# A change to a kernel

A Trainium2 kernel in raw Bass. Each change is traced through the code before it is run; then its result is given, and at the end why.

## The inputs

From the reference program:

~~~python
kernel_name = 'mk_seq_preln_d2_jaxref_r8_9f075a'
~~~

The reference program's inputs, by name, type and shape:

~~~text
L0_attn_x: float32 [1, 1024, 512]
L0_attn_Wqkv: float32 [512, 384]
L0_attn_bqkv: float32 [384]
L0_attn_Wo: float32 [128, 512]
L0_attn_bo: float32 [512]
L0_ffn_w1: float32 [1792, 512]
L0_ffn_mean_w1: float32 [1792, 512]
L0_ffn_w2: float32 [512, 1792]
L0_ffn_mean_w2: float32 [512, 1792]
L0_ffn_w3: float32 [1792, 512]
L0_ffn_mean_w3: float32 [1792, 512]
L1_attn_q_a_w: float32 [512, 192]
L1_attn_q_a_norm_w: float32 [192]
L1_attn_q_b_w: float32 [192, 6144]
L1_attn_kv_a_w: float32 [512, 128]
L1_attn_kv_a_norm_w: float32 [64]
L1_attn_kv_b_w: float32 [64, 8192]
L1_attn_o_w: float32 [4096, 512]
L1_attn_idx_wq_w: float32 [512, 2048]
L1_attn_idx_wk_w: float32 [512, 128]
L1_attn_idx_weights_w: float32 [512, 16]
L1_ffn_lora_A: float32 [8, 16, 512]
L1_ffn_lora_B: float32 [8, 512, 16]
L1_ffn_W: float32 [512, 512]
L1_ffn_bias: float32 [512]
L1_ffn_lora_weights: float32 [8]
~~~

## The kernel

This version passes the check below. Parts that the changes do not touch are left out, as marked.

~~~python
from contextlib import ExitStack
import numpy as np
import concourse.bass as bass
from concourse import mybir
F32 = mybir.dt.float32
F32R = mybir.dt.float32r
BF16 = mybir.dt.bfloat16
I8 = mybir.dt.int8
ALU = mybir.AluOpType
ACT = mybir.ActivationFunctionType
AXX = mybir.AxisListType.X
P = 128
S = 1024
HID = 512
NT = S // P
# ... lines 16 to 19 left out
HEADS, NOPE, ROPE, VD = 32, 128, 64, 128
QKD = NOPE + ROPE
QR, KR = 192, 64
IDXH, IDXD, TOPK = 16, 128, 128
PAIRS = HEADS // 2
LATW = QR + KR + ROPE + IDXH
# ... lines 26 to 28 left out
FUTURE = -3.0e38
TAKEN = -3.3e38
WCHUNKS = 2 * NI + 16
TRI = [P * (t * (t + 1) // 2) for t in range(NT + 1)]
def ds(start, size):
    return bass.ds(start, size)
# ... lines 35 to 66 stand in the diff
    for _c in range(1 if _i % NT < 4 else 2):
        GROUPS[_i].append((_c, sum(map(len, GROUPS))))
NG = sum(map(len, GROUPS))
def build(nc, x_in, wqkv, bqkv, wo, bo, w1, m1, w2, m2, w3, m3, qa, qan, qb, kva, kvan, kvb, ow,
          iwq, iwk, iww, lA, lB, lW, lbias, lcoef, cos_q, sin_q, cos_k, sin_k, out,
          wq_d, wuvo_d):
    ctx = ExitStack()
    with ctx:
        def sem(name):
            return ctx.enter_context(nc.semaphore(name))
        def sbin(scope, name, shape, dt=F32):
            return scope.enter_context(nc.sbuf_tensor(name, shape, dt))
# ... lines 79 to 81 left out
        xn_h = sb("xn_h", [P, NK, S], F32R)
        xn_l = sb("xn_l", [P, NK, S], F32R)
        ident = sb("ident", [P, P])
# ... lines 85 to 93 left out
        ps = ctx.enter_context(nc.psum_tensor("ps", [P, 8, 512], F32))
# ... lines 95 to 131 left out
        latT_h = sbin(l_scope, "latT_h", [P, 4, S], F32R)
        latT_l = sbin(l_scope, "latT_l", [P, 4, S], F32R)
        v3 = sbin(l_scope, "v3", [P, NT, 3 * KR], F32R)
        mbias = sbin(l_scope, "mbias", [P, TRI[NT]], BF16)
        cosq = sbin(l_scope, "cosq", [P, S])
        sinq = sbin(l_scope, "sinq", [P, S])
# ... lines 138 to 142 left out
        iqT_l = sbin(i_scope, "iqT_l", [P, S], F32R)
# ... lines 144 to 146 left out
        relu = sbin(i_scope, "relu", [P, 2, S])
# ... lines 148 to 153 left out
        norm_bc = sbin(t_scope, "norm_bc", [P, QR + KR])
# ... lines 155 to 163 left out
        kvb_raw = sbin(r_scope, "kvb_raw", [KR, 512])
        ow_raw = sbin(r_scope, "ow_raw", [P, 2, HID])
        qbT = sbin(r_scope, "qbT", [P, 2, QR])
        kvbT = sbin(r_scope, "kvbT", [P, 4, KR])
        pr_out = sbin(r_scope, "pr_out", [P, 256 + 512])
        pq = [sbin(r_scope, f"pq{m}", [P, 2, 384], F32R) for m in range(2)]
        pu = [sbin(r_scope, f"pu{m}", [P, HID], F32R) for m in range(2)]
        r_scope.close()
        i_scope.close()
        h_scope = ExitStack()
        wq_h = sbin(h_scope, "wq_h", [P, 2, 384], F32R)
        wq_l = sbin(h_scope, "wq_l", [P, 2, 384], F32R)
# ... lines 176 to 183 stand in the diff
        pTa_l = sbin(h_scope, "pTa_l", [P, 4, 512], F32R)
        ol_half = sbin(h_scope, "ol_half", [P, 512])
        ol_f = sbin(h_scope, "ol_f", [P, 512])
        ol_h = sbin(h_scope, "ol_h", [P, S], F32R)
        ol_l = sbin(h_scope, "ol_l", [P, S], F32R)
        h_scope.close()
# ... lines 190 to 202 left out
        def sems(prefix, names):
            return [sem(prefix + n) for n in names.split()]
# ... lines 205 to 218 left out
        hd_ldq, hd_ldu, hd_q, hd_rm, hd_rot = sems("hd_", "ldq ldu q rm rot")
        hd_qhi, hd_qlo, hd_qalo = sems("hd_", "qhi qlo qalo")
        hd_s, hd_max, hd_exp, hd_rec, hd_p, hd_tr, hd_hi, hd_lo = sems("hd_", "s max exp rec p tr hi lo")
        hd_o, hd_ocp, hd_of, hd_ohi, hd_olo = sems("hd_", "o ocp of ohi olo")
        hd_y, hd_x, hd_wz = sems("hd_", "y x wz")
# ... lines 224 to 228 left out
        def wait_apart(e, s, value):
            e.wait_ge(s, value)
            e.sem_inc(passed, 1)
        def f(ap):
            return ap.bitcast(F32)
        def mm3(pe, dst, lh, ll, rh, rl, start, stop):
            pe.matmul(dst, lh, rl, start=start, stop=False)
            pe.matmul(dst, ll, rh, start=False, stop=False)
            return pe.matmul(dst, lh, rh, start=False, stop=stop)
        def tile(t):
            return slice(t * P, (t + 1) * P)
# ... lines 240 to 249 left out
        def _(sp):
# ... lines 251 to 278 left out
            for k in range(NK):
                sp.dma_start(wlat_raw[:, k, 0:QR], qa[tile(k), :]).then_inc(ld_l, 16)
                sp.dma_start(wlat_raw[:, k, QR:QR + KR + ROPE], kva[tile(k), :]).then_inc(ld_l, 16)
                sp.dma_start(wlat_raw[:, k, QR + KR + ROPE:LATW], iww[tile(k), :]).then_inc(ld_l, 16)
            sp.dma_start(norm_bc[:, 0:QR], row(qan, QR)).then_inc(ld_l, 16)
            sp.dma_start(norm_bc[:, QR:QR + KR], row(kvan, KR)).then_inc(ld_l, 16)
            sp.dma_start(cosk[:], cos_k).then_inc(ld_l, 16)
            sp.dma_start(sink[:], sin_k).then_inc(ld_l, 16)
            sp.dma_start(cosq[:], cos_q).then_inc(ld_l, 16)
            sp.dma_start(sinq[:], sin_q).then_inc(ld_l, 16)
# ... lines 289 to 303 left out
            def load_wq(pair):
                for m, dst in enumerate((wq_h, wq_l)):
                    sp.dma_start(f(dst[:, 0, :]), wq_d[m, 0:P, ds(pair * 384, 384)]).then_inc(hd_ldq, 16)
                    sp.dma_start(f(dst[0:QR - P, 1, :]), wq_d[m, P:QR, ds(pair * 384, 384)]).then_inc(hd_ldq, 16)
            def load_wuvo(pair):
                for m, dst in enumerate((wuvo_h, wuvo_l)):
                    sp.dma_start(f(dst[:]), wuvo_d[m, ds(pair * P, P), :]).then_inc(hd_ldu, 16)
            load_wq(0)
            load_wuvo(0)
            with sp.Fori(1, PAIRS) as j:
                wait_apart(sp, hd_q, 6 * j)
                load_wq(j)
                wait_apart(sp, hd_y, NT * j + 1)
# ... lines 317 to 331 left out
        def _(pool):
# ... lines 333 to 338 left out
            for chunk in range(WCHUNKS):
# ... lines 340 to 342 left out
                pool.tensor_tensor(slot, slot, base[m][:, s * width:(s + 1) * width], ALU.subtract).then_inc(wt_d, 1)
# ... lines 344 to 349 left out
            def split_index():
                pool.tensor_copy(iwq_h[:], iwq_raw[:])
                pool.drain()
                pool.tensor_tensor(iwq_l[:], iwq_raw[:], f(iwq_h[:]), ALU.subtract).then_inc(ix_w, 1)
# ... lines 354 to 367 left out
            with pool.Fori(0, PAIRS) as j:
                wait_apart(pool, pr_ldq, 48 * j + 48)
                wait_apart(pool, pr_st, 96 * j + 1)
                for k, r in ((0, slice(0, P)), (1, rem)):
# ... lines 372 to 376 left out
                    for a in range(2):
                        src = raw[:, 1 - a, NOPE:QKD]
                        c = slice(P + a * ROPE, P + (a + 1) * ROPE)
                        pool.tensor_tensor(pq[1][r, k, c], src, f(pq[0][r, k, c]), ALU.subtract)
# ... lines 381 to 392 left out
                pool.tensor_tensor(pq[1][:, 0, 0:P], pr_out[:, 0:P], f(pq[0][:, 0, 0:P]), ALU.subtract)
                pool.tensor_tensor(pu[1][:], pr_out[:, 256:768], f(pu[0][:]), ALU.subtract)
                pool.drain()
                pool.tensor_copy(pq[0][rem, 1, 0:P], pr_out[rem, P:256])
                pool.drain()
                pool.tensor_tensor(pq[1][rem, 1, 0:P], pr_out[rem, P:256], f(pq[0][rem, 1, 0:P]), ALU.subtract)
                pool.drain().then_inc(pr_sp, 1)
            meet(pool, 3)
# ... lines 401 to 434 stand in the diff
            COPY = ACT.Copy
            def sqrt(k, n):
                act.wait_ge(rs_v, k + 1)
                act.activation(rs_sqrt[:, 0:n], rs_var[:, 0:n], ACT.Sqrt).then_inc(rs_s, 1)
            def norm_hi(l):
                for t in range(NT):
                    act.wait_ge(ln_tr, NT * l + t + 1)
                    act.activation(xn_h[:, :, tile(t)], ps[:, t % 2, :].rearrange("p (k s) -> p k s", k=NK),
                                   COPY).then_inc(ln_hi, 1)
# ... lines 444 to 461 left out
            for kind, i in ATT_ORDER:
                if kind == "S":
# ... lines 464 to 469 left out
                elif kind == "T":
                    for c in range(2):
                        act.wait_ge(at_tr, 2 * i + c + 1)
                        act.activation(pTx_h[:, 4 * c:4 * c + 4, tile(i % 4)],
                                       ps[:, 4 + c, :].rearrange("p (k s) -> p k s", k=4), COPY).then_inc(at_hi, 1)
                elif kind == "O":
                    act.wait_ge(at_o, i + 1)
                    act.activation(oT_h[:], ps[:, 6, :], COPY).then_inc(at_ohi, 1)
# ... lines 478 to 483 left out
            def weight_hi(g, par, k):
                act.wait_ge(ff_tr, 3 * g + k + 1)
                act.activation(wc_h[:, par, k, :], ps[:, 6 + (3 * par + k) % 2, :], COPY).then_inc(ff_hi, 1)
            with act.Fori(0, 2) as half:
                for k in range(3):
                    weight_hi(half * NI, 0, k)
                def step(s, par, last=False):
# ... lines 491 to 498 left out
                    act.activation(hT_h[:, par, :], hf[:], COPY).then_inc(ff_hhi, 1)
# ... lines 500 to 509 left out
            for t in range(NT):
                act.wait_ge(lt_mm, t + 1)
                act.activation(lat[:, t, :], ps[:, 2 + t % 2, 0:LATW], COPY).then_inc(lt_ev, 1)
            sqrt(3, 16)
            for t in range(NT):
                act.wait_ge(lt_tr, t + 1)
                src = ps[:, 4 + t % 2, :]
                act.activation(latT_h[:, 0, tile(t)], src[:, 0:P], COPY)
                act.activation(latT_h[0:QR - P, 1, tile(t)], ps[0:QR - P, 4 + t % 2, P:2 * P], COPY)
                act.activation(latT_h[:, 2:4, tile(t)], src[:, 2 * P:4 * P].rearrange("p (k s) -> p k s", k=2), COPY)
                act.drain().then_inc(lt_hi, 1)
            for b in range(2):
                act.wait_ge(ix_q, b + 1)
                act.activation(ikT_h[:, b * 512:(b + 1) * 512], ps[:, b, :], COPY).then_inc(ix_qhi, 1)
            with act.Fori(0, IDXH) as n:
                for b in range(2):
                    act.wait_ge(ix_q, 2 * n + b + 3)
                    act.activation(iqT_h[:, b * 512:(b + 1) * 512], ps[:, b, :], COPY).then_inc(ix_qhi, 1)
# ... lines 528 to 533 left out
            with act.Fori(0, PAIRS) as j:
                act.wait_ge(pr_t, 2 * j + 2)
                act.activation(kvbT[:].rearrange("p a n -> p (a n)"), ps[:, 0, 0:4 * KR], COPY).then_inc(pr_tev, 1)
                act.wait_ge(pr_t, 2 * j + 3)
                act.activation(qbT[:].rearrange("p a n -> p (a n)"), ps[:, 1, 0:2 * QR], COPY).then_inc(pr_tev, 1)
                act.wait_ge(pr_mm, j + 2)
                act.wait_ge(pr_sp, j + 1)
                act.activation(pr_out[:, 0:P], ps[:, 6, 0:P], COPY, scale=-float(QKD) ** -0.5)
                act.activation(pr_out[0:QR - P, P:256], ps[0:QR - P, 6, P:256], COPY,
                               scale=-float(QKD) ** -0.5)
                act.activation(pr_out[:, 256:768], ps[:, 7, :], COPY)
                act.drain().then_inc(pr_ev, 1)
                wait_apart(act, pr_sp, j + 2)
                for m in range(2):
                    act.dma_start(wq_d[m, 0:P, ds(j * 384, 384)], f(pq[m][:, 0, :])).then_inc(pr_st, 16)
                    act.dma_start(wq_d[m, P:QR, ds(j * 384, 384)], f(pq[m][0:QR - P, 1, :])).then_inc(pr_st, 16)
# ... lines 550 to 570 stand in the diff
                    elif kind == "T":
                        t = i % NT
# ... lines 573 to 604 stand in the diff
            act.wait_ge(en_tb, 1)
            act.wait_ge(en_c, 1)
            act.activation(lBT[:], ps[:, 0, :], ACT.Identity, scale=lc2_col[:]).then_inc(en_bt, 1)
            for k in range(NK):
                act.wait_ge(en_tw, k + 1)
                act.activation(lWT[:, k, :], ps[:, 1 + k, :], COPY).then_inc(en_wt, 1)
        @block.vector
        def _(dve):
# ... lines 613 to 616 left out
            dve.drain().then_inc(hd_lo, 2)
            dve.drain().then_inc(hd_of, 1)
            dve.drain().then_inc(hd_x, NT)
            def rsqrt(k, n):
# ... lines 621 to 623 left out
                dve.reciprocal(r, rs_sqrt[:, 0:n])
                dve.drain()
                dve.tensor_tensor(q, r, r, ALU.mult)
                dve.drain()
                dve.tensor_tensor(q, q, v, ALU.mult)
                dve.drain()
                dve.tensor_scalar(q, q, -0.5, 1.5, ALU.mult, ALU.add)
                dve.drain()
                dve.tensor_tensor(r, r, q, ALU.mult)
                dve.drain()
            def split(hi, lo, src):
                dve.tensor_copy(hi, src)
                dve.drain()
                return dve.tensor_tensor(lo, src, f(hi), ALU.subtract)
            def norm(l, k):
# ... lines 639 to 648 left out
                def lo(t):
                    dve.wait_ge(ln_hi, NT * l + t + 1)
                    dve.tensor_tensor(xn_l[:, :, tile(t)], ps[:, t % 2, :].rearrange("p (k s) -> p k s", k=NK),
                                      f(xn_h[:, :, tile(t)]), ALU.subtract).then_inc(ln_lo, 1)
                for t in range(NT):
                    if t >= 2:
                        dve.wait_ge(ln_tr, NT * l + t - 1)
                    dve.tensor_scalar(xn_t[:, t % 2, :], xt(t), mv[:, t, 0:1], rs_out[:, t:t + 1],
                                      ALU.subtract, ALU.mult).then_inc(ln_xn, 1)
# ... lines 658 to 683 left out
            for kind, i in ATT_ORDER:
# ... lines 685 to 690 left out
                elif kind == "T":
                    for c in range(2):
                        dve.wait_ge(at_hi, 2 * i + c + 1)
                        dst = (slice(None), slice(4 * c, 4 * c + 4), tile(i % 4))
                        dve.tensor_tensor(pTx_l[dst], ps[:, 4 + c, :].rearrange("p (k s) -> p k s", k=4),
                                          f(pTx_h[dst]), ALU.subtract).then_inc(at_lo, 1)
                elif kind == "O":
                    dve.wait_ge(at_ohi, i + 1)
                    dve.tensor_tensor(oT_l[:], ps[:, 6, :], f(oT_h[:]), ALU.subtract).then_inc(at_ot, 1)
                    dve.reciprocal(sm0[:, 3 * NT + 4 * i:3 * NT + 4 * i + 4], sm0[:, 2 * NT + 4 * i:2 * NT + 4 * i + 4])
                    dve.drain()
                else:
                    dve.wait_ge(at_y, i + 1)
                    dve.scalar_tensor_tensor(xt(i), ps[:, 7, :], sm0[:, 3 * NT + i:3 * NT + i + 1], xt(i),
                                             ALU.mult, ALU.add).then_inc(at_x, 1)
# ... lines 706 to 713 left out
            def effective(s, k):
# ... lines 715 to 721 left out
                dve.scalar_tensor_tensor(dst, sg, coef[:, k:k + 1], bs, ALU.mult, ALU.add).then_inc(ff_we, 1)
            def weight_lo(g, par, k):
                dve.wait_ge(ff_hi, 3 * g + k + 1)
                dve.tensor_tensor(wc_l[:, par, k, :], ps[:, 6 + (3 * par + k) % 2, :], f(wc_h[:, par, k, :]),
                                  ALU.subtract).then_inc(ff_lo, 1)
            with dve.Fori(0, 2) as half:
# ... lines 728 to 732 left out
                def step(s, par, ahead=True, last=False):
# ... lines 734 to 740 left out
                    dve.tensor_tensor(hf[:], ps[:, 5, :], silu[:], ALU.mult).then_inc(ff_mul, 1)
                    dve.drain()
                    dve.wait_ge(ff_hhi, g + 1)
                    dve.tensor_tensor(hT_l[:, par, :], hf[:], f(hT_h[:, par, :]), ALU.subtract).then_inc(ff_h, 1)
# ... lines 745 to 754 left out
                for i in range(4):
                    xs = x[:, ds((half * 4 + i) * HID, HID)]
                    dve.wait_ge(ff_y, 4 * half + i + 1)
                    dve.tensor_tensor(xs, xs, ps[:, i, :], ALU.add).then_inc(ff_x, 1)
# ... lines 759 to 801 left out
            for t in range(NT):
                dve.wait_ge(lt_hi, t + 1)
                src = ps[:, 4 + t % 2, :]
                dve.tensor_tensor(latT_l[:, 0, tile(t)], src[:, 0:P], f(latT_h[:, 0, tile(t)]), ALU.subtract)
                dve.tensor_tensor(latT_l[0:QR - P, 1, tile(t)], ps[0:QR - P, 4 + t % 2, P:2 * P],
                                  f(latT_h[0:QR - P, 1, tile(t)]), ALU.subtract)
                dve.tensor_tensor(latT_l[:, 2:4, tile(t)], src[:, 2 * P:4 * P].rearrange("p (k s) -> p k s", k=2),
                                  f(latT_h[:, 2:4, tile(t)]), ALU.subtract)
                dve.drain().then_inc(lt_lo, 1)
            def index_lo(hi, lo, b, count):
                c = slice(512 * b, 512 * b + 512)
                dve.wait_ge(ix_qhi, count)
                dve.tensor_tensor(lo[:, c], ps[:, b, :], f(hi[:, c]), ALU.subtract).then_inc(ix_qlo, 1)
            for b in range(2):
                index_lo(ikT_h, ikT_l, b, b + 1)
            with dve.Fori(0, IDXH) as n:
# ... lines 818 to 820 left out
                for t in range(1, NT):
# ... lines 822 to 824 left out
                    dve.scalar_tensor_tensor(at, relu[:, t % 2, 0:w], iw[:, t, ds(n, 1)], at, ALU.mult, ALU.add)\
                        .then_inc(ix_acc, 1)
                dve.drain()
            for t in range(1, NT):
                at = acc[:, TRI[t] - P:TRI[t + 1] - P]
                dve.wait_ge(ix_mask, t + 1)
                with dve.Fori(0, TOPK // 8):
                    dve.max(top8[:], at)
                    dve.drain()
                    dve.match_replace(at, top8[:], at, TAKEN)
# ... lines 835 to 911 stand in the diff
            dve.tensor_scalar(lc2_col[:], lc_col[:], LORA_SCALE, None, ALU.mult).then_inc(en_c, 1)
            for t in range(NT):
                dve.tensor_tensor(xt(t), xt(t), row_bc[:], ALU.add)
            for k in range(NK):
                dve.wait_ge(en_wt, k + 1)
                dve.wait_ge(en_mm, k + 1)
                dve.tensor_tensor(wfin_f[:, k, :], ps[:, (5, 6, 7, 0)[k], :], lWT[:, k, :], ALU.add)
                dve.drain()
                split(wfin_h[:, k, :], wfin_l[:, k, :], wfin_f[:, k, :])
                dve.drain().then_inc(en_w, 1)
            for t in range(NT):
                dve.wait_ge(en_y, t + 1)
                dve.tensor_tensor(xt(t), xt(t), ps[:, 1 + t % 2, :], ALU.add).then_inc(en_o, 1)
        @block.tensor
        def _(pe):
# ... lines 927 to 933 left out
            pe.drain().then_inc(hd_y, 1)
            pe.wait_ge(consts, 1)
            def norm_tr(l):
                for t in range(NT):
# ... lines 938 to 940 left out
                    for k in range(NK):
                        last = pe.transpose(ps[:, t % 2, tile(k)], xn_t[:, t % 2, tile(k)], ident[:])
# ... lines 943 to 997 left out
            with pe.Fori(0, 2) as half:
# ... lines 999 to 1005 left out
                def project(g, par, k, done):
# ... lines 1007 to 1010 left out
                    last.then_inc(done, 1)
# ... lines 1012 to 1019 left out
                def step(s, par, before="run", last=False):
# ... lines 1021 to 1063 left out
            for t in range(NT):
# ... lines 1065 to 1070 left out
                pe.transpose(ps[:, b, 3 * P:4 * P], latn[:, t, QR + KR:QR + KR + P], ident[:]).then_inc(lt_tr, 1)
            pe.wait_ge(lt_lo, NT)
            with pe.Fori(0, IDXH) as n:
                pe.wait_ge(ix_qlo, 2 * n + 2)
                index_project(n + 2)
                for t in range(1, NT):
# ... lines 1077 to 1079 left out
                    for b in range(1 if t < 4 else 2):
                        c = slice(512 * b, min(w, 512 * b + 512))
                        last = mm3(pe, ps[:, 2 + 2 * (t % 2) + b, 0:c.stop - c.start], iqT_h[:, tile(t)],
                                   iqT_l[:, tile(t)], ikT_h[:, c], ikT_l[:, c], True, True)
                    last.then_inc(ix_s, 1)
            with pe.Fori(0, PAIRS) as j:
                wait_apart(pe, pr_ldq, 48 * j + 48)
                for a in range(4):
                    last = pe.transpose(ps[:, 0, a * KR:(a + 1) * KR], kvb_raw[:, tile(a)], ident[0:KR, 0:KR])
                last.then_inc(pr_t, 1)
                for h in range(2):
                    pe.transpose(ps[:, 1, h * QR:h * QR + P], qb_raw[:, 0, h * QKD:h * QKD + NOPE], ident[:])
                    last = pe.transpose(ps[:, 1, h * QR + P:(h + 1) * QR],
                                        qb_raw[0:QR - P, 1, h * QKD:h * QKD + NOPE], ident[0:QR - P, 0:QR - P])
                last.then_inc(pr_t, 1)
                pe.wait_ge(pr_tev, 2 * j + 2)
                for h in range(2):
                    c = slice(h * KR, (h + 1) * KR)
                    pe.matmul(ps[:, 6, c], qbT[:, h, 0:P], kvbT[:, 2 * h, :], start=True, stop=True)
                    pe.matmul(ps[0:QR - P, 6, P + h * KR:P + (h + 1) * KR], qbT[:, h, P:QR], kvbT[:, 2 * h, :],
                              start=True, stop=True)
                pe.wait_ge(pr_ldo, 16 * j + 16)
                for h in range(2):
                    last = pe.matmul(ps[h * KR:(h + 1) * KR, 7, :], kvbT[:, 2 * h + 1, :], ow_raw[:, h, :],
# ... lines 1104 to 1189 stand in the diff
            for k in range(NK):
                last = pe.transpose(ps[:, 0, tile(k)], lB_sb[:, k, :], ident[:])
            last.then_inc(en_tb, 1)
            for k in range(NK):
                for c in range(NK):
                    last = pe.transpose(ps[:, 1 + k, tile(c)], lW_sb[:, c, tile(k)], ident[:])
# ... lines 1196 to 1200 left out
            for t in range(NT):
                if t >= 2:
                    pe.wait_ge(en_o, t - 1)
                for k in range(NK):
                    last = mm3(pe, ps[:, 1 + t % 2, :], xn_h[:, k, tile(t)], xn_l[:, k, tile(t)],
# ... lines 1206 to 1212 left out
def rope_tables():
    inv = (np.float32(1.0) / np.float32(10000.0) ** (np.arange(0, ROPE, 2, dtype=np.float32) / np.float32(ROPE)))
    ang = np.arange(S, dtype=np.float32)[:, None] * inv.astype(np.float32)[None, :]
# ... lines 1216 to 1218 left out
    cos_q = np.tile(np.repeat(cos, 2, axis=1).T, (2, 1)) * scale
    sin_q = np.tile((np.repeat(sin, 2, axis=1) * sign).T, (2, 1)) * scale
    cos_k, sin_k = (np.ascontiguousarray(a.reshape(NT, P, ROPE // 2).transpose(1, 0, 2)) for a in (cos, sin))
    return {"cos_q": np.ascontiguousarray(cos_q), "sin_q": np.ascontiguousarray(sin_q), "cos_k": cos_k, "sin_k": sin_k}
def kernel(**inputs):
# ... lines 1224 to 1227 left out
    for name, a in [(n, inputs[n]) for n in _INS] + list(rope_tables().items()):
        a = np.ascontiguousarray(a)
        arrays[f"in_{name}"] = a
        args.append(nc.dram_tensor(f"in_{name}", a.shape, F32, kind="ExternalInput").ap())
    args.append(nc.dram_tensor("out", (1, S, HID), F32, kind="ExternalOutput").ap())
    for name, shape in (("wq", (2, QR, PAIRS * 384)), ("wuvo", (2, PAIRS * P, HID))):
        args.append(nc.dram_tensor(name, shape, F32).ap())
    build(nc, *args)
    return _run(nc, [arrays], core_ids=[0]).results[0]["out"]
~~~

## The check

Each version is built for the chip and then run in the instruction-level simulator with its race detector on. The run must end, and the outputs must be finite and agree with the reference within bounds. A version can fail by a data race, a semaphore race, a deadlock, NaN or inf, wrong values, a read of memory that it has not written, or a refusal by the build. The simulator fills memory that was never written with NaN and refuses most reads of bytes that still belong to an earlier tile.

## Change 1, to the kernel above

~~~diff
--- before.py
+++ after.py
@@ -35,32 +35,21 @@
 ATT_ORDER = [("S", 0), ("S", 1), ("T", 0), ("S", 2), ("T", 1), ("S", 3), ("T", 2), ("S", 4), ("T", 3), ("S", 5),
              ("O", 0), ("T", 4), ("Y", 0), ("Y", 1), ("Y", 2), ("Y", 3), ("S", 6), ("T", 5), ("S", 7), ("T", 6),
              ("T", 7), ("O", 1), ("Y", 4), ("Y", 5), ("Y", 6), ("Y", 7)]
-HEAD_ORDER = []
-for _i in range(16):
-    HEAD_ORDER.append(("S", _i))
-    if _i >= 3:
-        HEAD_ORDER.append(("T", _i - 3))
-    if _i >= 7 and _i % 4 == 3:
-        HEAD_ORDER.append(("V", _i // 4 - 1))
-HEAD_ORDER += [("T", 13), ("W", 2), ("T", 14), ("Q", 0), ("T", 15), ("R", 0)] + [("Y", _t) for _t in range(4)]
-HEAD_ORDER += [("V", 3), ("W", 3), ("Q", 1), ("Y", 4), ("Y", 5), ("R", 1), ("Y", 6), ("Y", 7)]
-Y_BANKS = (7, 1, 0, 5, 0, 5, 7, 1)
-LO_ORDER, EVAC_ORDER = [], []
-for _kind, _i in HEAD_ORDER:
-    if _kind == "V" and _i < 2:
-        continue
-    LO_ORDER.append((_kind, _i))
-    if _i in (8, 12) and _kind == "S":
-        LO_ORDER.append(("V", _i // 4 - 2))
-    if _i in (5, 9) and _kind == "T":
-        LO_ORDER.append(("W", _i // 4 - 1))
-for _kind, _i in HEAD_ORDER:
-    EVAC_ORDER.append((_kind, _i))
-    if _kind == "T" and EVAC_ORDER[-2:][0] == ("S", _i + 3):
-        EVAC_ORDER[-2:] = [("T", _i), ("S", _i + 3)]
-    if _i in (5, 9) and _kind == "T":
-        EVAC_ORDER.append(("W", _i // 4 - 1))
-Q_BANKS = ((2, 0, 1), (4, 3, 2))
+PE_ORDER = """S2 S3 T0 S4 Q0 T1 S5 T2 Q1 S6 T3 S7 T4 Q2 V0 S8 T5 S9 T6 Q3 S10 T7 S11 T8 V1 S12 T9 S13 T10
+    S14 T11 S15 T12 V2 T13 T14 T15 Y0 Y1 S16 Y2 Y3 V3 Q4 S17 Q5 Y4 Y5 Y6 Y7"""
+DVE_ORDER = """S2 S3 T0 S4 Q0 T1 S5 T2 Q1 S6 T3 S7 T4 S8 V0 Q2 T5 W0 S9 T6 S10 Q3 T7 S11 T8 S12 V1 T9 W1 S13
+    T10 S14 T11 S15 T12 V2 T13 W2 T14 T15 Y0 Y1 S16 Y2 Y3 V3 W3 S17 Q4 Y4 Q5 Y5 Y6 Y7"""
+ACT_ORDER = """S2 T0 S3 T1 S4 T2 S5 T3 S6 T4 S7 Q2 V0 T5 S8 W0 T6 S9 R0 T7 S10 T8 S11 V1 T9 S12 W1
+    T10 S13 T11 S14 T12 S15 V2 T13 W2 T14 T15 S16 V3 W3 S17 Q5 R1"""
+POOL_ORDER = "S2 S3 S4 S5 S6 G0 S7 S8 S9 R0 S10 S11 S12 S13 S14 S15 S16 G1 S17 R1"
+def steps(order, pair, last):
+    for step in order.split():
+        kind, i = step[0], int(step[1:])
+        ahead = kind in "QGR" or i >= 16
+        if not (ahead and last):
+            yield kind, i % 16, pair + 1 if ahead else pair
+Q_BANKS = (7, 6, 7, 7, 4, 6)
+Y_BANKS = (7, 1, 3, 5, 7, 1, 3, 5)
 GROUPS = []
 for _i in range(16):
     GROUPS.append([])
@@ -176,8 +165,8 @@
         wuvo_h = sbin(h_scope, "wuvo_h", [P, HID], F32R)
         wuvo_l = sbin(h_scope, "wuvo_l", [P, HID], F32R)
         rop = sbin(h_scope, "rop", [P, 2, 2, 512])
-        qc_h = sbin(h_scope, "qc_h", [P, 2, S], F32R)
-        qc_l = sbin(h_scope, "qc_l", [P, 2, S], F32R)
+        qc_h = [sbin(h_scope, f"qc_h{m}", [P, 2, S], F32R) for m in range(2)]
+        qc_l = [sbin(h_scope, f"qc_l{m}", [P, 2, S], F32R) for m in range(2)]
         pm = sbin(h_scope, "pm", [P, 4, S])
         smx = sbin(h_scope, "smx", [P, 48])
         pTa_h = sbin(h_scope, "pTa_h", [P, 4, 512], F32R)
@@ -401,34 +390,31 @@
             pool.memset(f(wq_h[QR - P:P, 1, :]), 0.0)
             pool.memset(f(wq_l[QR - P:P, 1, :]), 0.0)
             pool.drain().then_inc(hd_wz, 1)
-            def scale_tile(j, i):
-                w = (i % NT + 1) * P
-                wait_apart(pool, hd_rec, 16 * j + i + 1)
-                pool.tensor_scalar(pm[:, i % 4, 0:w], pm[:, i % 4, 0:w], smx[:, 32 + i:33 + i], 0.0,
-                                   ALU.mult, ALU.add).then_inc(hd_p, 1)
-            def query_rope(pair, n):
-                wait_apart(pool, hd_rm, 2 * pair + n + 1)
-                pool.tensor_tensor(rop[:, n, 0, :], rop[:, n, 0, :], rop[:, n, 1, :], ALU.add)
-                pool.drain().then_inc(hd_rot, 1)
-            def query_rope_lo(pair, n):
-                c = slice(512 * n, 512 * n + 512)
-                pool.drain()
-                wait_apart(pool, hd_qhi, 4 * pair + 2 * n + 2)
-                pool.tensor_tensor(qc_l[KR:P, 0, c], rop[KR:P, n, 0, :], f(qc_h[KR:P, 0, c]), ALU.subtract)
-                pool.tensor_tensor(qc_l[0:KR, 1, c], rop[0:KR, n, 0, :], f(qc_h[0:KR, 1, c]), ALU.subtract)
-                pool.drain().then_inc(hd_qlo, 1)
-            def pair(j, last):
-                for i in range(16):
-                    scale_tile(j, i)
-                for n in range(0 if last else 2):
-                    query_rope(j + 1, n)
-                    query_rope_lo(j + 1, n)
-            for n in range(2):
-                query_rope(0, n)
-                query_rope_lo(0, n)
-            with pool.Fori(0, PAIRS - 1) as j:
-                pair(j, False)
-            pair(PAIRS - 1, True)
+            def pair_work(j, par, last, order=POOL_ORDER):
+                for kind, i, p in steps(order, j, last):
+                    if kind == "S":
+                        w = (i % NT + 1) * P
+                        wait_apart(pool, hd_rec, 16 * p + i + 1)
+                        pool.tensor_scalar(pm[:, i % 4, 0:w], pm[:, i % 4, 0:w], smx[:, 32 + i:33 + i], 0.0,
+                                           ALU.mult, ALU.add).then_inc(hd_p, 1)
+                    elif kind == "G":
+                        wait_apart(pool, hd_rm, 4 * p + 2 * i + 2)
+                        pool.tensor_tensor(rop[:, i, 0, :], rop[:, i, 0, :], rop[:, i, 1, :], ALU.add)
+                        pool.drain().then_inc(hd_rot, 1)
+                    else:
+                        c = slice(512 * i, 512 * i + 512)
+                        qh, ql = qc_h[1 - par], qc_l[1 - par]
+                        pool.drain()
+                        wait_apart(pool, hd_qhi, 4 * p + 2 * i + 2)
+                        pool.tensor_tensor(ql[KR:P, 0, c], rop[KR:P, i, 0, :], f(qh[KR:P, 0, c]), ALU.subtract)
+                        pool.tensor_tensor(ql[0:KR, 1, c], rop[0:KR, i, 0, :], f(qh[0:KR, 1, c]), ALU.subtract)
+                        pool.drain().then_inc(hd_qlo, 1)
+            pair_work(-1, 1, False, "G0 R0 G1 R1 S16 S17")
+            with pool.Fori(0, PAIRS // 2 - 1) as q:
+                pair_work(2 * q, 0, False)
+                pair_work(2 * q + 1, 1, False)
+            pair_work(PAIRS - 2, 0, False)
+            pair_work(PAIRS - 1, 1, True)
             meet(pool, 4)
         @block.scalar
         def _(act):
@@ -550,21 +536,11 @@
                     act.dma_start(wuvo_d[m, ds(j * P, P), :], f(pu[m][:])).then_inc(pr_st, 16)
             act.wait_ge(pr_st, 96 * PAIRS + 1)
             meet(act, 3)
-            def query_hi_abs(pair, n):
-                c = slice(512 * n, 512 * n + 512)
-                act.wait_ge(hd_q, 6 * pair + 3 * n + 3)
-                act.activation(qc_h[0:KR, 0, c], ps[0:KR, Q_BANKS[n][0], :], COPY)
-                act.activation(qc_h[KR:P, 1, c], ps[KR:P, Q_BANKS[n][0], :], COPY).then_inc(hd_qhi, 1)
-            def query_hi_rope(pair, n):
-                c = slice(512 * n, 512 * n + 512)
-                act.wait_ge(hd_rot, 2 * pair + n + 1)
-                act.activation(qc_h[KR:P, 0, c], rop[KR:P, n, 0, :], COPY)
-                act.activation(qc_h[0:KR, 1, c], rop[0:KR, n, 0, :], COPY).then_inc(hd_qhi, 1)
-            def pair_work(j, last):
-                for kind, i in EVAC_ORDER:
+            def pair_work(j, par, last, order=ACT_ORDER):
+                for kind, i, p in steps(order, j, last):
                     if kind == "S":
                         w = (i % NT + 1) * P
-                        act.wait_ge(hd_max, 16 * j + i + 1)
+                        act.wait_ge(hd_max, 16 * p + i + 1)
                         act.activation(pm[:, i % 4, 0:w], pm[:, i % 4, 0:w], ACT.Exp, bias=smx[:, i:i + 1],
                                        scale=-1.0, accum_out=smx[:, 16 + i:17 + i])
                         act.drain().then_inc(hd_exp, 1)
@@ -573,32 +549,37 @@
                         dst = pTa_h[:] if t < 4 else pTx_h
                         for c, g in GROUPS[i]:
                             nk = min(4, t + 1 - 4 * c)
-                            act.wait_ge(hd_tr, NG * j + g + 1)
+                            act.wait_ge(hd_tr, NG * p + g + 1)
                             act.activation(dst[:, 4 * c:4 * c + nk, tile(t % 4)],
                                            ps[:, 4 + g % 2, 0:nk * P].rearrange("p (k s) -> p k s", k=nk),
                                            COPY).then_inc(hd_hi, 1)
                     elif kind == "V":
                         h, b = divmod(i, 2)
                         mine, other = slice(KR * h, KR * h + KR), slice(KR * (1 - h), KR * (1 - h) + KR)
-                        act.wait_ge(hd_o, 4 * j + i + 1)
+                        act.wait_ge(hd_o, 4 * p + i + 1)
                         act.activation(ol_half[mine, :], ps[other, 6, :], COPY).then_inc(hd_ocp, 1)
                     elif kind == "W":
                         h, b = divmod(i, 2)
                         mine = slice(KR * h, KR * h + KR)
-                        act.wait_ge(hd_of, 4 * j + i + 2)
+                        act.wait_ge(hd_of, 4 * p + i + 2)
                         act.activation(ol_h[mine, 512 * b:512 * b + 512], ol_f[mine, :], COPY).then_inc(hd_ohi, 1)
                     elif kind == "Q":
-                        if not last:
-                            query_hi_abs(j + 1, i)
-                    elif kind == "R":
-                        if not last:
-                            query_hi_rope(j + 1, i)
-            for n in range(2):
-                query_hi_abs(0, n)
-                query_hi_rope(0, n)
-            with act.Fori(0, PAIRS - 1) as j:
-                pair_work(j, False)
-            pair_work(PAIRS - 1, True)
+                        n, bank = i // 3, Q_BANKS[i]
+                        c = slice(512 * n, 512 * n + 512)
+                        act.wait_ge(hd_q, 6 * p + i + 1)
+                        act.activation(qc_h[1 - par][0:KR, 0, c], ps[0:KR, bank, :], COPY)
+                        act.activation(qc_h[1 - par][KR:P, 1, c], ps[KR:P, bank, :], COPY).then_inc(hd_qhi, 1)
+                    else:
+                        c = slice(512 * i, 512 * i + 512)
+                        act.wait_ge(hd_rot, 2 * p + i + 1)
+                        act.activation(qc_h[1 - par][KR:P, 0, c], rop[KR:P, i, 0, :], COPY)
+                        act.activation(qc_h[1 - par][0:KR, 1, c], rop[0:KR, i, 0, :], COPY).then_inc(hd_qhi, 1)
+            pair_work(-1, 1, False, "Q2 R0 Q5 R1 S16 S17")
+            with act.Fori(0, PAIRS // 2 - 1) as q:
+                pair_work(2 * q, 0, False)
+                pair_work(2 * q + 1, 1, False)
+            pair_work(PAIRS - 2, 0, False)
+            pair_work(PAIRS - 1, 1, True)
             meet(act, 4)
             sqrt(4, NT)
             norm_hi(3)
@@ -835,77 +816,69 @@
                     dve.drain()
                 dve.tensor_scalar(mbias[:, TRI[t]:TRI[t + 1]], at, TAKEN, BIG, ALU.not_equal, ALU.mult)
             meet(dve, 3)
-            def query_rotate(pair, n):
-                c = slice(512 * n, 512 * n + 512)
-                _, b_own, b_partner = Q_BANKS[n]
-                dve.wait_ge(hd_q, 6 * pair + 3 * n + 1)
-                dve.tensor_tensor(rop[:, n, 0, :], ps[:, b_own, :], cosq[:, c], ALU.mult)
-                dve.wait_ge(hd_q, 6 * pair + 3 * n + 2)
-                dve.tensor_tensor(rop[:, n, 1, :], ps[:, b_partner, :], sinq[:, c], ALU.mult)
-                dve.drain().then_inc(hd_rm, 1)
-            def query_abs_lo(pair, n):
-                c = slice(512 * n, 512 * n + 512)
-                b_abs = Q_BANKS[n][0]
-                dve.wait_ge(hd_qhi, 4 * pair + 2 * n + 1)
-                dve.tensor_tensor(qc_l[0:KR, 0, c], ps[0:KR, b_abs, :], f(qc_h[0:KR, 0, c]), ALU.subtract)
-                dve.tensor_tensor(qc_l[KR:P, 1, c], ps[KR:P, b_abs, :], f(qc_h[KR:P, 1, c]), ALU.subtract)\
-                    .then_inc(hd_qalo, 1)
-            def pair_work(j, last):
-                def rec(i):
-                    dve.wait_ge(hd_exp, 16 * j + i + 1)
-                    dve.reciprocal(smx[:, 32 + i:33 + i], smx[:, 16 + i:17 + i]).then_inc(hd_rec, 1)
-                for kind, i in LO_ORDER:
+            def reciprocal(count, i):
+                dve.wait_ge(hd_exp, count)
+                dve.reciprocal(smx[:, 32 + i:33 + i], smx[:, 16 + i:17 + i]).then_inc(hd_rec, 1)
+            def pair_work(j, par, last, order=DVE_ORDER):
+                for kind, i, p in steps(order, j, last):
                     if kind == "S":
                         t = i % NT
                         w = (t + 1) * P
                         if i >= 4:
-                            dve.wait_ge(hd_tr, NG * j + GROUPS[i - 4][-1][1] + 1)
-                        wait_apart(dve, hd_s, 16 * j + i + 1)
+                            dve.wait_ge(hd_tr, NG * p + GROUPS[i - 4][-1][1] + 1)
+                        wait_apart(dve, hd_s, 16 * p + i + 1)
                         dve.tensor_tensor_reduce(out=pm[:, i % 4, 0:w], in0=two_banks(2 * (i % 2), w),
                                                  in1=mbias[:, TRI[t]:TRI[t + 1]], scale=1.0, scalar=3.0 * BIG,
                                                  op0=ALU.add, op1=ALU.min, accum_out=smx[:, i:i + 1])
                         dve.drain().then_inc(hd_max, 1)
-                        if i >= 1:
-                            rec(i - 1)
-                        if i == 15:
-                            rec(15)
+                        if i not in (0, 1):
+                            reciprocal(16 * p + i, i - 1)
+                        if i in (0, 1, 15):
+                            reciprocal(16 * p + i + 1, i)
                     elif kind == "T":
                         t = i % NT
                         dh, dl = (pTa_h[:], pTa_l[:]) if t < 4 else (pTx_h, pTx_l)
                         for c, g in GROUPS[i]:
                             nk = min(4, t + 1 - 4 * c)
                             at = (slice(None), slice(4 * c, 4 * c + nk), tile(t % 4))
-                            dve.wait_ge(hd_hi, NG * j + g + 1)
+                            dve.wait_ge(hd_hi, NG * p + g + 1)
                             dve.tensor_tensor(dl[at], ps[:, 4 + g % 2, 0:nk * P].rearrange("p (k s) -> p k s", k=nk),
                                               f(dh[at]), ALU.subtract).then_inc(hd_lo, 1)
                     elif kind == "V":
                         h, b = divmod(i, 2)
                         r, c = slice(KR * h, KR * h + KR), slice(512 * b, 512 * b + 512)
-                        dve.wait_ge(hd_ocp, 4 * j + i + 1)
+                        dve.wait_ge(hd_ocp, 4 * p + i + 1)
                         dve.tensor_tensor(ol_f[r, :], ps[r, 6, :], ol_half[r, :], ALU.add)
                         dve.drain().then_inc(hd_of, 1)
                     elif kind == "W":
                         h, b = divmod(i, 2)
                         r, c = slice(KR * h, KR * h + KR), slice(512 * b, 512 * b + 512)
-                        dve.wait_ge(hd_ohi, 4 * j + i + 1)
+                        dve.wait_ge(hd_ohi, 4 * p + i + 1)
                         dve.tensor_tensor(ol_l[r, c], ol_f[r, :], f(ol_h[r, c]), ALU.subtract).then_inc(hd_olo, 1)
                         dve.drain()
                     elif kind == "Q":
-                        if not last:
-                            query_rotate(j + 1, i)
-                    elif kind == "R":
-                        if not last:
-                            query_abs_lo(j + 1, i)
+                        (n, piece), bank = divmod(i, 3), Q_BANKS[i]
+                        c = slice(512 * n, 512 * n + 512)
+                        if piece < 2:
+                            dve.wait_ge(hd_q, 6 * p + i + 1)
+                            dve.tensor_tensor(rop[:, n, piece, :], ps[:, bank, :], (cosq, sinq)[piece][:, c], ALU.mult)\
+                                .then_inc(hd_rm, 1)
+                        else:
+                            qh, ql = qc_h[1 - par], qc_l[1 - par]
+                            dve.wait_ge(hd_qhi, 4 * p + (1 if n == 0 else 3))
+                            dve.tensor_tensor(ql[0:KR, 0, c], ps[0:KR, bank, :], f(qh[0:KR, 0, c]), ALU.subtract)
+                            dve.tensor_tensor(ql[KR:P, 1, c], ps[KR:P, bank, :], f(qh[KR:P, 1, c]), ALU.subtract)\
+                                .then_inc(hd_qalo, 1)
                     else:
-                        dve.wait_ge(hd_y, NT * j + i + 2)
+                        dve.wait_ge(hd_y, NT * p + i + 2)
                         dve.tensor_tensor(xt(i), xt(i), ps[:, Y_BANKS[i], :], ALU.add).then_inc(hd_x, 1)
                 dve.drain()
-            for n in range(2):
-                query_rotate(0, n)
-                query_abs_lo(0, n)
-            with dve.Fori(0, PAIRS - 1) as j:
-                pair_work(j, False)
-            pair_work(PAIRS - 1, True)
+            pair_work(-1, 1, False, "Q0 Q1 Q2 Q3 Q4 Q5 S16 S17")
+            with dve.Fori(0, PAIRS // 2 - 1) as q:
+                pair_work(2 * q, 0, False)
+                pair_work(2 * q + 1, 1, False)
+            pair_work(PAIRS - 2, 0, False)
+            pair_work(PAIRS - 1, 1, True)
             meet(dve, 4)
             norm(3, 4)
             dve.wait_ge(ld_e, 16 * (3 + NK + LORA_N))
@@ -1104,86 +1077,91 @@
                                      start=True, stop=True)
                 last.then_inc(pr_mm, 1)
             meet(pe, 3)
-            def query_project(pair, n):
-                c = slice(512 * n, 512 * n + 512)
-                for w, bank in zip((1, 2, 0), Q_BANKS[n][1:] + Q_BANKS[n][:1]):
-                    for k in range(2):
-                        last = mm3(pe, ps[:, bank, :], wq_h[:, k, tile(w)], wq_l[:, k, tile(w)],
-                                   latT_h[:, k, c], latT_l[:, k, c], k == 0, k == 1)
-                    last.then_inc(hd_q, 1)
-            def pair_work(j, last_pair):
-                for kind, i in HEAD_ORDER:
+            def pair_work(j, par, last, order=PE_ORDER):
+                for kind, i, p in steps(order, j, last):
                     if kind == "S":
                         h, t = divmod(i, NT)
                         w = (t + 1) * P
+                        q = par if i >= 2 else 1 - par
                         if i in (0, 4):
-                            pe.wait_ge(hd_qlo, 2 * j + i // 4 + 1)
-                            pe.wait_ge(hd_qalo, 2 * j + i // 4 + 1)
-                        if i == 0:
-                            pe.wait_ge(hd_x, NT * j + 5)
-                        if i == 1:
-                            pe.wait_ge(hd_rm, 2 * j + 2)
-                        if i == 4:
-                            pe.wait_ge(hd_x, NT * j + NT)
-                        if i >= 2:
-                            pe.wait_ge(hd_max, 16 * j + i - 1)
+                            pe.wait_ge(hd_qlo, 2 * p + i // 4 + 1)
+                            pe.wait_ge(hd_qalo, 2 * p + i // 4 + 1)
+                        if i in (4, 5):
+                            pe.wait_ge(hd_x, NT * p + i + 2)
+                        if i >= 2 or order == PE_ORDER:
+                            pe.wait_ge(hd_max, 16 * p + i - 1)
                         for b in range(1 if t < 4 else 2):
                             c = slice(512 * b, min(w, 512 * b + 512))
-                            last = mm3(pe, ps[:, 2 * (i % 2) + b, 0:c.stop - c.start], qc_h[:, h, tile(t)],
-                                       qc_l[:, h, tile(t)], latT_h[:, 2 + h, c], latT_l[:, 2 + h, c], True, True)
-                        last.then_inc(hd_s, 1)
+                            done = mm3(pe, ps[:, 2 * (i % 2) + b, 0:c.stop - c.start], qc_h[q][:, h, tile(t)],
+                                       qc_l[q][:, h, tile(t)], latT_h[:, 2 + h, c], latT_l[:, 2 + h, c], True, True)
+                        done.then_inc(hd_s, 1)
                     elif kind == "T":
                         t = i % NT
-                        pe.wait_ge(hd_p, 16 * j + i + 1)
+                        pe.wait_ge(hd_p, 16 * p + i + 1)
                         for c, g in GROUPS[i]:
-                            pe.wait_ge(hd_lo, NG * j + g + 1)
+                            pe.wait_ge(hd_lo, NG * p + g + 1)
+                            if g == 0:
+                                pe.wait_ge(hd_rm, 4 * p + 4)
                             if g == 1:
-                                pe.wait_ge(hd_x, NT * j + 6)
+                                pe.wait_ge(hd_x, NT * p + NT)
                             for k in range(min(4, t + 1 - 4 * c)):
-                                last = pe.transpose(ps[:, 4 + g % 2, tile(k)], pm[:, i % 4, tile(4 * c + k)], ident[:])
-                            last.then_inc(hd_tr, 1)
+                                done = pe.transpose(ps[:, 4 + g % 2, tile(k)], pm[:, i % 4, tile(4 * c + k)], ident[:])
+                            done.then_inc(hd_tr, 1)
                     elif kind == "V":
                         h, b = divmod(i, 2)
                         end = GROUPS[4 * i + 3][-1][1]
                         ph, pl = (pTa_h, pTa_l) if b == 0 else (pTx_h, pTx_l)
-                        pe.wait_ge(hd_lo, NG * j + end + 3)
-                        pe.wait_ge(hd_of, 4 * j + i + 1)
+                        pe.wait_ge(hd_lo, NG * p + end + 3)
+                        pe.wait_ge(hd_of, 4 * p + i + 1)
+                        if i == 0 and not last:
+                            pe.wait_ge(hd_rm, 4 * p + 6)
+                        elif i == 0:
+                            pe.wait_ge(hd_qalo, 2 * p + 2)
                         nk = 4 * b + 4
                         for k in range(nk):
                             q = slice(max(0, k - 4 * b) * P, 512)
                             v = v3[:, k, h * KR:h * KR + P]
                             pe.matmul(ps[:, 6, q], v, pl[:, k, q], start=k == 0, stop=False)
-                            last = pe.matmul(ps[:, 6, q], v, ph[:, k, q], start=False, stop=k == nk - 1)
-                        last.then_inc(hd_o, 1)
+                            done = pe.matmul(ps[:, 6, q], v, ph[:, k, q], start=False, stop=k == nk - 1)
+                        done.then_inc(hd_o, 1)
                     elif kind == "Q":
-                        if last_pair:
-                            continue
                         if i == 0:
-                            pe.wait_ge(hd_ldq, 64 * j + 128)
-                            pe.wait_ge(hd_max, 16 * j + 16)
-                        else:
-                            pe.wait_ge(hd_qalo, 2 * j + 3)
-                        query_project(j + 1, i)
+                            pe.wait_ge(hd_ldq, 64 * p + 64)
+                            if order == PE_ORDER:
+                                pe.wait_ge(hd_x, NT * p - 3)
+                        elif i == 1:
+                            if order == PE_ORDER:
+                                pe.wait_ge(hd_qalo, 2 * p)
+                        elif i == 2:
+                            pe.wait_ge(hd_rm, 4 * p + 1)
+                        elif i == 3:
+                            pe.wait_ge(hd_qalo, 2 * p + 1)
+                        elif i == 5:
+                            pe.wait_ge(hd_rm, 4 * p + 2)
+                            pe.wait_ge(hd_of, 4 * p + 1)
+                        w, c = (1, 2, 0)[i % 3], slice(512 * (i // 3), 512 * (i // 3) + 512)
+                        for k in range(2):
+                            done = mm3(pe, ps[:, Q_BANKS[i], :], wq_h[:, k, tile(w)], wq_l[:, k, tile(w)],
+                                       latT_h[:, k, c], latT_l[:, k, c], k == 0, k == 1)
+                        done.then_inc(hd_q, 1)
                     elif kind == "Y":
-                        pe.wait_ge(hd_olo, 4 * j + (3 if i < 4 else 4))
-                        pe.wait_ge(hd_ldu, 32 * j + 32)
-                        if i in (1, 2):
-                            if not last_pair:
-                                pe.wait_ge(hd_rm, 2 * j + 3)
+                        pe.wait_ge(hd_olo, 4 * p + (3 if i < 4 else 4))
+                        pe.wait_ge(hd_ldu, 32 * p + 32)
+                        if i == 0 and not last:
+                            pe.wait_ge(hd_rm, 4 * p + 7)
                         elif i == 3:
-                            pe.wait_ge(hd_lo, NG * (j + 1) + 2)
-                        else:
-                            pe.wait_ge(hd_x, NT * j + NT + {0: 0, 4: 3, 5: 4, 6: 1, 7: 2}[i])
+                            pe.wait_ge(hd_lo, NG * (p + 1) + 2)
+                        elif i >= 4:
+                            pe.wait_ge(hd_x, NT * p + NT + i - 3)
                         mm3(pe, ps[:, Y_BANKS[i], :], ol_h[:, tile(i)], ol_l[:, tile(i)], wuvo_h[:], wuvo_l[:],
                             True, True).then_inc(hd_y, 1)
             pe.wait_ge(hd_wz, 1)
-            pe.wait_ge(hd_ldq, 64)
-            query_project(0, 0)
-            pe.wait_ge(hd_qalo, 1)
-            query_project(0, 1)
-            with pe.Fori(0, PAIRS - 1) as j:
-                pair_work(j, False)
-            pair_work(PAIRS - 1, True)
+            pair_work(-1, 1, False, "Q0 Q1 Q2 Q3 Q4 Q5 S16 S17")
+            with pe.Fori(0, PAIRS // 2 - 1) as q:
+                pair_work(2 * q, 0, False)
+                pair_work(2 * q + 1, 1, False)
+            pair_work(PAIRS - 2, 0, False)
+            pair_work(PAIRS - 1, 1, True)
             meet(pe, 4)
             norm_tr(3)
             pe.wait_ge(ld_e, 16 * (3 + NK + LORA_N))
~~~

### Trace

1. Hunks in order.
 - Constants: `HEAD_ORDER` and its derived lists give way to four per-engine order strings and `steps`. `Q_BANKS = (7, 6, 7, 7, 4, 6)`, `Y_BANKS = (7, 1, 3, 5, 7, 1, 3, 5)`.
 - Buffers: `qc_h` and `qc_l` become pairs of `[P, 2, S]` tensors.
 - Pool: `pair_work` with kinds S, G, R; touches `pm`, `smx`, `rop`, `ql`, and `hd_rec`, `hd_p`, `hd_rm`, `hd_rot`, `hd_qhi`, `hd_qlo`.
 - Scalar: Exp, T, V, W, Q, R with pair index `p`; `hd_qhi` is raised by Q2, R0, Q5, R1.
 - Vector: `pair_work` with a new `reciprocal(count, i)`; `hd_rm` is now raised four times per pair.
 - Tensor: scores of tiles 0 and 1 of the next pair (S16, S17) move into the current pair; bank waits are rewritten.

2. `steps` and parity. `ahead = kind in "QGR" or i >= 16`, yielding `i % 16` and `pair + 1`. The prologue `pair_work(-1, 1, False, ...)` gives p = 0 and writes `qc_h[1 - par]` = `qc_h[0]`. PE S16/S17 take `q = par if i >= 2 else 1 - par` = 0. Pair 0 (par 0) reads `qc_h[0]` for S2..S15 and fills `qc_h[1]`; pair 1 uses index 1. On the last pair the ahead steps are dropped. Parity closes.

3. Space. Two more F32R `[P, 2, S]` tensors add 2 × 8 KiB = 16 KiB per partition. Several allocations (lines 79 to 81, 85 to 93, 95 to 131) are left out, so the total cannot be formed.

4. PSUM banks. S uses 0/1 for even i and 2/3 for odd; T uses 4/5; V uses 6.
 - Is bank 1 free for S4? Y5 of the earlier pair raises `hd_x` to 8 + 8(p-1) + 6 = 8p + 6, and the wait is `NT * p + i + 2` = 8p + 6. For S5 and bank 3, Y6 gives 8p + 7, matched. T with g = 1 waits 8p + 8, Y7 on bank 5.
 - Q0 on bank 7 waits `NT * p - 3`; with p = j + 1 that is 8j + 5, the evacuation of Y4 of pair j-1 (8 + 8(j-1) + 5). Matched.
 - S16 waits `hd_max` 16p - 1 = 16j + 15, S14 read. S17 waits 16j + 16, S15 read.
 - Y2 on bank 3 follows `hd_olo` 4j + 3, raised by DVE W2, which stands after S15 in `DVE_ORDER`.
 These close.

5. Query counts. DVE raises `hd_rm` at Q0, Q1, Q3, Q4: 4p+1 to 4p+4. Pool G waits 4p + 2 and 4p + 4. ACT raises `hd_qhi` as Q2, R0, Q5, R1; DVE waits 4p+1 and 4p+3, Pool 4p+2 and 4p+4. In the prologue PE Q2 needs `hd_rm` 1, Q3 needs `hd_qalo` 1, Q5 needs `hd_rm` 2 and `hd_of` 1 (raised to 1 at the start). No cycle appears.

6. `pm` reuse by S16. Tile 0 overwrites `pm[:, 0]`, last read by T12 of pair j. There is no `hd_tr` wait for i < 4, so is the order kept? DVE runs T12 through T15 before S16, and each T waits `hd_hi`, which ACT raises only after `hd_tr`. It closes.

7. The reciprocal counts. The new lines are:
 `if i not in (0, 1): reciprocal(16 * p + i, i - 1)` and
 `if i in (0, 1, 15): reciprocal(16 * p + i + 1, i)`.
 By hand for p = 0:
 - i = 0: `reciprocal(1, 0)`, `hd_rec` = 1.
 - i = 1: `reciprocal(2, 1)`, `hd_rec` = 2.
 - i = 2: 2 is not in (0, 1), so `reciprocal(2, 1)` again: column 33 is rewritten and `hd_rec` = 3.
 - i = 3: `reciprocal(3, 2)`, `hd_rec` = 4.
 - i = 15: `reciprocal(15, 14)` gives 16, then `reciprocal(16, 15)` gives 17.
 That is 17 increments per pair. The removed code made 16: `rec(i - 1)` for i = 1..15 plus `rec(15)`. Pool still waits `hd_rec, 16 * p + i + 1`.

8. What does Pool's early wait let through? Pool S2 of pair 0 waits `hd_rec` >= 3. The third increment is the duplicate, whose own wait `hd_exp` >= 2 has been met since S17. So Pool may start
 `pool.tensor_scalar(pm[:, 2, 0:w], pm[:, 2, 0:w], smx[:, 34:35], ...)`
 as soon as DVE has raised `hd_max` 3 and done the duplicate. ACT's Exp on `pm[:, 2, 0:w]` waits only `hd_max` >= 3, so it and Pool read and write the same bytes with nothing between them. `smx[:, 34]` is written by DVE's `reciprocal(3, 2)` inside S3, after `hd_exp` 3; Pool's read does not wait for that either. Could another wait on Pool hold it? Its order is S2 S3 S4 with only `hd_rec` in the S branch. It does not close.

9. Does the duplicate write collide as well? Pool S17 (tile 1, p = 0) reads `smx[:, 33]` after `hd_rec` 2. The duplicate rewrites `smx[:, 33]` after `hd_s` >= 3. PE S2 waits `hd_max` >= 2 and not `hd_p`, so Pool's read of column 33 has no order against DVE's second write. The value is the same, but the accesses are unordered. The Trainium skill's overview states that engines run in parallel and synchronize only through semaphores, so no order comes from elsewhere.

10. Later tiles and pairs. For S3 Pool waits 4, met by the reciprocal of tile 2, so every tile from 2 on is one early in pair 0. For p = 1 the surplus is already 1 before tile 0, and it grows by one per pair. The overcount never blocks: each wait is met sooner, so a hang is not the outcome. `hd_rec` is raised only by DVE, in its program order, so the increments themselves do not compete.

11. Which symptom comes first? The unordered `smx[:, 33]` and `pm[:, 2]` / `smx[:, 34]` accesses occur in pair 0, on every schedule, because no wait path exists. Pool could also multiply by an unwritten or stale `smx[:, 34]`, giving NaN or wrong values, but that reaches an output far later, while the race detector meets the conflicting access itself. The unformed space sum leaves a smaller chance of a refusal. The forecast is a data race, caused by `if i not in (0, 1)` repeating the reciprocal of tile 1 and letting Pool run one tile ahead.

Verdict before the run: it fails with a data race (chance of passing: 3 in 100).

### Result

The version read memory that it had not written, or went out of bounds.

~~~text
RuntimeError: Attempt to read data for sbuf tensor smx (id: 96) accessed memory that's potentially conflicting with
  - pq1 (line 67, 
~~~

## Trying a fix

Steps 7 and 8 found this fault. The message, cut after `pq1 (line 67,`, names `smx` (id 96) as read while its bytes belong to `pq1`: likely Pool's early read of column 34. The reciprocal at `i = 2` must go; tile 1 already has its own.

~~~diff
--- before.py
+++ after.py
@@ -832,5 +832,5 @@
                                                  op0=ALU.add, op1=ALU.min, accum_out=smx[:, i:i + 1])
                         dve.drain().then_inc(hd_max, 1)
-                        if i not in (0, 1):
+                        if i not in (0, 1, 2):
                             reciprocal(16 * p + i, i - 1)
                         if i in (0, 1, 15):
~~~

Tiles 0 and 1 raise `hd_rec` to 16p + 1 and 16p + 2, S3 to S15 raise it to 16p + 15, and the last call gives 16p + 16. Pool's wait for tile 2 then needs the reciprocal in S3, which PE reaches before T2, so no cycle arises. Space already passed allocation. The bank and query waits close by hand; a second fault hidden in the rewritten orders is the remaining risk. Chance of passing: 88 in 100.

The patched version passed the check.

The pass confirms that the duplicate was the fault and that the orders and the space hold in the simulator; it does not show which instruction made the refused read, and the patched version was not run on a chip. The patch cures the fault and gives up no part of the change. By count, `if i in (0, 15)` with `if i not in (0, 1)` kept would also give 16 per pair.

## Why change 1 failed

The rule that decides the case is the check's own: most reads of bytes that still belong to an earlier tile are refused. Before the change, `rec(i - 1)` for tiles 0 to 14 and `rec(15)` gave one increment per tile in tile order, so each count that Pool waited for followed the write of the column it read.

A chip could be harmed (not run): the Trainium skill's overview says engines synchronize only through semaphores, so Pool may scale by leftover or stale reciprocals while ScalarE may still be writing `pm`.

The trace in hindsight. Step 11 went wrong; the mechanism in steps 7 and 8 is right. It ranked "a data race" first on the ground that the unwritten `smx[:, 34]` "reaches an output far later". That treated the unwritten read only as a source of NaN. The stated check refuses the read itself, and the code prints the condition: `r_scope.close()` precedes `smx = sbin(h_scope, "smx", [P, 48])`, and column 34 has no writer before `reciprocal(3, 2)`. That writer must still follow S3's reduction and `hd_exp` 3, so Pool's read very likely comes before its first write.

Step 8 noted "does not wait for that either" without asking what those bytes held at first use.

Step 9 also has a wrong count: for i = 2 and p = 0, `pe.wait_ge(hd_max, 16 * p + i - 1)` waits for 1, not 2. Its conclusion stands, since PE S2 still does not wait for `hd_p`.

The other faults, the `pm[:, 2]` overlap with Exp and step 9's rewrite of column 33, are real missing orders by the code, though the message shows neither. The patched version has neither: Pool's count for tile 2 again follows `reciprocal(3, 2)`, and column 33 is written once per pair.

To carry over. When a change moves or adds semaphore increments, count them per iteration against the consumer's formula, and check that each count still follows the write that it stands for. A surplus lets the consumer pass early. If its read can then come before the first write of bytes that an earlier tensor held, the simulator may refuse that read before it reports a race.
